# A change to a kernel

A Trainium2 kernel in raw Bass. Each change is traced through the code before it is run; then its result is given, and at the end why.

## The inputs

From the reference program:

~~~python
kernel_name = 'mk_conv_attn_hybrid_d2_conv_nchw384_r4_2e5aeb'
~~~

The reference program's inputs, by name, type and shape:

~~~text
x: float32 [32, 96, 32, 32]
L0_conv_qkv_w: float32 [96, 288]
L0_conv_proj_w: float32 [96, 96]
L0_conv_proj_b: float32 [96]
L0_conv_ln_g: float32 [96]
L0_conv_ln_b: float32 [96]
L0_conv_fc1_w: float32 [96, 384]
L0_conv_fc1_b: float32 [384]
L0_conv_fc2_w: float32 [384, 96]
L0_conv_fc2_b: float32 [96]
L1_attn_Wk: float32 [96, 96]
L1_attn_Wq: float32 [96, 96]
L1_attn_Wv: float32 [96, 96]
L1_attn_Wp: float32 [96, 96]
L1_attn_bp: float32 [96]
L1_ffn_W1: float32 [384, 96]
L1_ffn_b1: float32 [384]
L1_ffn_W2: float32 [96, 384]
L1_ffn_b2: float32 [96]
~~~

## The kernel

This version passes the check below. Parts that the changes do not touch are left out, as marked.

~~~python
import concourse.bass as bass
from concourse import mybir
from contextlib import ExitStack
import math
FP32 = mybir.dt.float32
BF16 = mybir.dt.bfloat16
U32 = mybir.dt.uint32
ALU = mybir.AluOpType
ACT = mybir.ActivationFunctionType
AX = mybir.AxisListType
BATCH, C, SIDE = 32, 96, 32
L = SIDE * SIDE
P = 128
TILES = L // P
BANK = 512
HIDDEN = 4 * C
CHUNKS = HIDDEN // P
GN_CH = C // 32
LIN_HEADS, LIN_DIM = 8, C // 8
HEADS, HD = 6, C // 6
ROWS = L * C // HD
NHEADS = BATCH * HEADS
# ... lines 23 to 32 stand in the diff
    shape[axis] = n
    return ap.broadcast_to(shape)
def _above(sem_wait, sem, value):
    if not isinstance(value, int) or value > 0:
        sem_wait(sem, value)
def _constants(nc, ctx):
    def sb(name, shape, dt=FP32):
        return ctx.enter_context(nc.sbuf_tensor(name, shape, dt))
# ... lines 41 to 47 stand in the diff
    w["w_lin"] = sb("w_lin", [C, 4 * C])
    w["wq_t"] = sb("wq_t", [C, C])
    w["fc1"] = sb("fc1", [C, HIDDEN])
    w["fc1_bias"] = sb("fc1_bias", [P, CHUNKS])
    w["fc2"] = sb("fc2", [P, CHUNKS, C])
    w["proj"] = sb("proj", [C, C])
# ... lines 54 to 61 left out
def prepare(nc, w, A):
    ctx = ExitStack()
    with ctx:
        def sb(name, shape, dt=FP32):
            return ctx.enter_context(nc.sbuf_tensor(name, shape, dt))
        def sem(name):
            return ctx.enter_context(nc.semaphore(name))
# ... lines 69 to 94 left out
        bank = [ctx.enter_context(nc.psum_tensor(f"prep{i}", [P, BANK], FP32)) for i in range(8)]
# ... lines 96 to 119 left out
        with nc.Block() as block:
            @block.sync
            def _(sp):
                with nc.allow_non_contiguous_dma(reason="bias columns, once"):
                    for dst, src in loads:
                        sp.dma_start(dst, src).then_inc(loaded, 16)
                sp.wait_ge(loaded, 16 * NLOADS)
            @block.gpsimd
            def _(pool):
                def link(ins, n):
                    ins.then_inc(made, 1)
                    pool.wait_ge(made, n)
                link(pool.memset(w["ident"][:, :], 0.0), 1)
                link(pool.affine_select(out=w["ident"][:, :], in_=w["ident"][:, :], compare_op=ALU.not_equal,
                                        fill=1.0, base=0, pattern=[[-1, P]], channel_multiplier=1), 2)
                link(pool.memset(w["ident_bf"][:, :], 0.0), 3)
# ... lines 136 to 144 stand in the diff
                    v = w[name][:, :].rearrange("p (g d) -> p g d", d=size)
                    link(pool.memset(w[name][:, :], value), n + 1)
                    link(pool.affine_select(out=v, in_=v, compare_op=ALU.is_ge, fill=0.0, base=0,
                                            pattern=[[-size, C // size], [0, size]], channel_multiplier=1), n + 2)
                    link(pool.affine_select(out=v, in_=v, compare_op=ALU.is_ge, fill=0.0, base=size - 1,
                                            pattern=[[size, C // size], [0, size]], channel_multiplier=-1), n + 3)
                    n += 3
                link(pool.memset(w["centre"][:, :], -1.0 / C), n + 1)
                link(pool.affine_select(out=w["centre"][:, :], in_=w["centre"][:, :], compare_op=ALU.not_equal,
                                        fill=1.0 - 1.0 / C, base=0, pattern=[[-1, C]], channel_multiplier=1), n + 2)
                assert n + 2 == MADE
            @block.vector
            def _(dve):
                cnt = [0]
                def link(ins):
                    cnt[0] += 1
                    ins.then_inc(step, 1)
                    dve.wait_ge(step, cnt[0])
# ... lines 163 to 168 left out
                link(dve.tensor_scalar(g_fc1[:, :], fc1_raw[:, :], lng[:, 0:1], None, ALU.mult))
# ... lines 170 to 173 left out
                link(dve.tensor_copy(attn_raw[:, 3 * C:4 * C], w["ident"][0:C, 0:C]))
# ... lines 175 to 203 left out
            def _(pe):
                pe.wait_ge(step, 9)
                idn = w["ident"]
# ... lines 207 to 216 left out
                for k in range(CHUNKS):
                    mm = pe.transpose(bank[7][:, k * C:(k + 1) * C], w2_raw[:, k * P:(k + 1) * P], idn[0:C, 0:C])
                mm.then_inc(products, 1)
                pe.wait_ge(step, 20)
                for k in range(CHUNKS):
                    pe.matmul(bank[0][:, k * C:(k + 1) * C], fc2_t[:, k * P:(k + 1) * P], w["proj"][:, :],
# ... lines 223 to 234 stand in the diff
        for r in range(unroll):
            body(k * unroll + (first + r), r, k + first // unroll, lambda s: True)
    for i in range(last, items + stages - 1):
        peeled(i)
def _dmas(lap, slot, back, slots):
    return (lap + ((slot - back) // slots + 1)) * 16
def conv_block(nc, w, x_in, x1, rows):
    with ExitStack() as ctx:
        def sb(name, shape, dt=FP32):
            return ctx.enter_context(nc.sbuf_tensor("cb_" + name, shape, dt))
        def sem(name):
            return ctx.enter_context(nc.semaphore("cb_" + name))
        X = sb("x", [C, 2, L])
        XR = sb("x_again", [C, 2, L])
        X1 = sb("x1", [C, 2, L])
        XS = sb("xs", [C, 2, L])
# ... lines 251 to 254 left out
        QKV = sb("qkv", [P, 2, TILES, 4 * C])
        SQ = sb("squares", [P, TILES, 3 * C])
        NS = sb("norm_sums", [P, TILES, 16])
        NR = sb("norm_roots", [P, 2, TILES, 16])
        VS = sb("var_sums", [P, TILES])
# ... lines 260 to 262 left out
        KH = sb("k_hat", [P, 2, TILES, C])
        XN = sb("xn", [P, 2, TILES, C])
# ... lines 265 to 270 left out
        OH = sb("o_hat", [P, TILES, C])
        AM = sb("attn_matrix", [C, C])
        MM = sb("query_matrix", [C, C])
        XNT = sb("xn_t", [C, L])
        OHT = sb("o_hat_t", [C, L])
# ... lines 276 to 286 left out
        pq, pt, pf, po = (ctx.enter_context(nc.psum_tensor("cb_ps_" + n, [P, 2 * BANK], FP32))
                          for n in ("qkv", "turn", "hidden", "out"))
        KV, M_, G_ = po[0:C, 0:C], po[0:C, C:2 * C], po[0:C, 2 * C:2 * C + 3]
# ... lines 290 to 298 left out
        S = {n: sem(n) for n in names}
        def halves(ps):
            return ps[:, :].rearrange("p (a n) -> p a n", a=2)[:, :, 0:4 * C]
        with nc.Block() as block:
            @block.sync
            def _(sp):
                def body(i, r, lap, on):
                    if on(-1):
                        _above(sp.wait_ge, S["xs_ready"], i)
                        sp.dma_start(X[:, (r + 1) % 2, :], x_in[i + 1]).then_inc(x_loaded[(r + 1) % 2], 16)
                    if on(3):
                        _above(sp.wait_ge, S["x1_ready"], i - 4)
                        sp.dma_start(XR[:, (r + 1) % 2, :], x_in[i - 3]).then_inc(xr_loaded[(r + 1) % 2], 16)
                    if on(4):
                        sp.wait_ge(S["x1_ready"], i - 3)
                        sp.dma_start(x1[i - 4], X1[:, r, :]).then_inc(x1_stored[r], 16)
                    if on(7):
                        sp.wait_ge(S["low_ready"], i - 6)
# ... lines 317 to 320 left out
                for r in range(2):
                    sp.wait_ge(x1_stored[r], 16 * (BATCH // 2))
                    sp.wait_ge(rows_stored[r], 16 * (BATCH // 2))
            @block.vector
            def _(dve):
                def body(i, r, lap, on):
# ... lines 327 to 413 left out
            def _(pool):
                def body(i, r, lap, on):
# ... lines 416 to 443 left out
            def _(act):
                def body(i, r, lap, on):
# ... lines 446 to 452 left out
                    if on(5):
                        act.wait_ge(S["a_sums"], i - 4)
                        act.activation(AVR[:, :], AVS[:, :], ACT.Sqrt, bias=w["eps"][:, 0:1],
                                       scale=1.0 / C).then_inc(S["a_roots"], 1)
# ... lines 457 to 475 left out
                    if on(0):
                        act.wait_ge(S["gn_var"], i + 1)
                        act.activation(GV[:, 1:2], GV[:, 0:1], ACT.Sqrt, bias=w["eps"][0:C, 0:1],
                                       scale=-1.0).then_inc(S["gn_std"], 1)
                    if on(1):
                        act.wait_ge(S["norm_sums"], i)
                        act.activation(VR[:, :], VS[:, :], ACT.Sqrt, bias=w["eps"][:, 0:1],
                                       scale=1.0 / C).then_inc(S["norm_roots"], 1)
# ... lines 484 to 501 left out
            def _(pe):
# ... lines 503 to 508 left out
                def body(i, r, lap, on):
                    q = (r + 1) % 2
                    if on(2):
                        pe.wait_ge(S["xn_ready"], i - 1)
                        _above(pe.wait_ge, S["oht_ready"], i - 3)
                        for t in range(TILES):
                            mm = pe.transpose(pt[0:C, t * P:(t + 1) * P], XN[:, r, t, :], w["ident"][:, :])
# ... lines 516 to 519 left out
                    if on(2):
                        for t in range(TILES):
                            mm = pe.matmul(KV, KH[:, r, t, :], QKV[:, r, t, 2 * C:3 * C], start=(t == 0),
                                           stop=(t == TILES - 1))
                        mm.then_inc(S["kv_done"], 1)
# ... lines 525 to 543 left out
                    if on(3):
# ... lines 545 to 547 left out
                        for t in range(TILES):
                            mm = pe.transpose(pt[0:C, t * P:(t + 1) * P], OH[:, t, :], w["ident"][:, :])
                        mm.then_inc(S["oht_psum"], 1)
# ... lines 551 to 554 left out
                    if on(3):
                        if on(2):
                            pe.wait_ge(S["m_ready"], i - 1)
                        for a in range(2):
# ... lines 559 to 564 left out
                            mm = pe.matmul(po[0:C, half], w["proj"][:, :], OHT[:, half], start=False, stop=True)
                        mm.then_inc(S["out_done"], 1)
# ... lines 567 to 579 left out
                    if on(2):
                        pe.wait_ge(S["m_ready"], i - 1)
                        pe.wait_ge(S["hid_ready"], 6 * (i - 1))
                        for t in range(TILES):
                            c0 = (t // 4) * BANK + (t % 4) * C
                            mm = pe.matmul(pf[:, c0:c0 + C], XS[:, r, t * P:(t + 1) * P], MM[:, :], start=True,
                                           stop=True)
                        mm.then_inc(S["u_done"], 1)
                _pipeline(pe, body, BATCH, 7, 2)
# ... lines 589 to 594 left out
def _quarter(qb):
    half = TILES // 2
    return qb if qb < half else TILES - 1 - qb
def causal_attention(nc, w, rows, att):
    scale = C ** -0.5
    UNITS = _score_units()
    NU = len(UNITS)
    DIAG = 2
    HALF = TILES // 2
    WIDE = NU - DIAG
    SLOTS = 6
    BATCHES = {4: (0, 1, 2, 3, 4), 8: (5, 6, 7, 8)}
    QBANKS, KBANKS = 4, 2
    QUNITS = [(qb, k0, min(BANK, (qb + 1) * P - k0)) for qb in range(TILES)
              for k0 in range(0, (qb + 1) * P, BANK)]
    NQ = len(QUNITS)
    QSTEP = [0, 1, 2, 2, 3, 4, 5, 6, 6, 6, 7, 8]
# ... lines 612 to 618 stand in the diff
            return ctx.enter_context(nc.sbuf_tensor("at_" + name, shape, dt))
        def pb(name, shape, dt=FP32):
            return ctx.enter_context(nc.psum_tensor("at_ps_" + name, shape, dt))
        def sem(name):
            return ctx.enter_context(nc.semaphore("at_" + name))
        ST = sb("stacks", [P, SLOTS, TILES, PACK], U32)
        SPREAD = sb("spread", [P, SLOTS, 2, TILES, P], BF16)
        TURNED = sb("turned", [P, SLOTS, 2, TILES, P], BF16)
        V = sb("v", [P, SLOTS, TILES, VW])
        KT = TURNED[:, :, 0, :, :].rearrange("p s t n -> p s (t n)")
        QT = TURNED[:, :, 1, :, :].rearrange("p s t n -> p s (t n)")
        MX = sb("unit_max", [P, 2, TILES, 2])
        NM = sb("neg_max", [P, TILES])
        MP = sb("max_parts", [P, 2, P], BF16)
        MT = sb("max_rows", [2 * TILES, 2, P], BF16)
# ... lines 634 to 643 stand in the diff
        bank = pb("turn", [P, BANK])
        max_ps = bank[:, 2 * P:2 * P + P // 2].bitcast(BF16)
        out_ps = bank[:, 0:2 * P].rearrange("p (t d) -> p t d", d=VW)
        loaded = [sem(f"loaded{i}") for i in range(SLOTS)]
        stored = [sem(f"stored{i}") for i in range(SLOTS)]
# ... lines 649 to 658 stand in the diff
                def body(i, r, lap, on):
                    if on(0):
                        _above(sp.wait_ge, S["spread"], i)
                        sp.dma_start(ST[:, r, :, :], src[i]).then_inc(loaded[r], 16)
                    if on(1):
                        q = (r - 1) % SLOTS
                        if not on(0):
                            sp.wait_ge(S["spread"], i)
                        sp.dma_start_transpose(TURNED[:, q, :, :, :].rearrange("p m t n -> p (m t) n"),
                                               SPREAD[:, q, :, :, :].rearrange("p m t n -> p (m t n)")
                                               ).then_inc(turned_in[q], 16)
                    if on(6):
                        q = (r - 6) % SLOTS
                        sp.wait_ge(S["out_ready"], i - 5)
                        sp.dma_start(dst[i - 6][:, 0:HALF, :], AT[:, q, 0:HALF, :]).then_inc(stored[q], 16)
                        sp.dma_start(dst[i - 6][:, HALF:TILES, :], AT[:, q, TILES - 1:HALF - 1:-1, :]
                                     ).then_inc(stored[q], 16)
                _pipeline(sp, body, NHEADS, 7, SLOTS)
                for r in range(SLOTS):
                    sp.wait_ge(stored[r], 2 * 16 * (NHEADS // SLOTS))
            @block.gpsimd
            def _(pool):
                pool.memset(V[:, :, :, HD:VW], 0.0).then_inc(S["zeros_set"], 1)
                pool.wait_ge(S["zeros_set"], 1)
                pool.memset(V[:, :, :, HD:HD + 1], 1.0)
                pool.memset(SPREAD[:, :, :, :, STACK:P], 0.0).then_inc(S["ends_set"], 1)
# ... lines 685 to 688 left out
                def body(i, r, lap, on):
                    if on(0):
                        pool.wait_ge(loaded[r], _dmas(lap, r, 0, SLOTS))
                        _above(pool.wait_ge, S["values"], NU * (i - SLOTS + 1))
                        _above(pool.wait_ge, turned_in[r], _dmas(lap, r, SLOTS, SLOTS))
# ... lines 694 to 708 left out
                    if on(4):
                        slot = (r - 4) % SLOTS
                        pool.wait_ge(S["probs"], NU * (i - 4) + DIAG)
                        pool.tensor_tensor(TICK[:, slot % 2:slot % 2 + 1], ONE[:, :, 0], ONE[:, :, 0], ALU.mult)
                        blocks = DP[:, slot % 2, :, :].rearrange("p u (t n) -> p (u t) n", n=P)
                        pool.affine_select(out=blocks, in_=blocks, compare_op=ALU.is_ge, fill=0.0, base=0,
                                           pattern=[[0, TILES], [1, P]], channel_multiplier=-1
                                           ).then_inc(S["masked"], 1)
                _pipeline(pool, body, NHEADS, 7, SLOTS)
            @block.tensor
            def _(pe):
                def turn_max(h, slot, first):
                    pe.wait_ge(S["max_parts"], h + 1)
                    _above(pe.wait_ge, S["out_ready"], h - 2)
                    if first:
                        _above(pe.wait_ge, S["max_copied"], h)
                    pe.transpose(max_ps[:, :], MP[:, slot % 2, :], w["ident_bf"][:, :]
                                 ).then_inc(S["max_turned"], 1)
                def turn_out(h, turned):
                    pe.wait_ge(S["out_copied"], h + 1)
                    _above(pe.wait_ge, S["out_ready"], h)
                    if turned:
                        pe.wait_ge(S["max_copied"], h + 3)
                    for a in range(2):
                        mm = pe.transpose(bank[:, a * P:(a + 1) * P], OT[:, a * P:(a + 1) * P], w["ident"][:, :])
                    mm.then_inc(S["out_turned"], 1)
                def query_scores(h, r, lap, u):
                    slot = (r - 2) % SLOTS
                    qb, k0, n = QUNITS[u]
# ... lines 738 to 749 stand in the diff
                    _above(pe.wait_ge, S["probs"], NU * h + u - KBANKS + 1)
                    bank_k, c0 = (slot * NU + u) % KBANKS, 0
                    for kb, q0, n in UNITS[u]:
                        mm = pe.matmul(pk[:, bank_k, c0:c0 + n * P], KT[:, slot, kb * P:(kb + 1) * P],
                                       QT[:, slot, q0 * P:(q0 + n) * P], start=(c0 == 0), stop=True,
                                       skip_group_check=True)
                        c0 += n * P
                    mm.then_inc(S["k_scores"], 1)
                def values(h, slot, v):
# ... lines 759 to 761 left out
                    else:
                        pe.wait_ge(S["probs"], NU * h + u + 1)
                    if v == 0:
                        _above(pe.wait_ge, S["out_copied"], h)
                    probs = DP[:, slot % 2, u, :] if u < DIAG else PR[:, slot % 2, u - DIAG, :]
                    c0 = 0
                    for kb, q0, n in UNITS[u]:
                        for qb in range(q0, q0 + n):
                            row, col = VW * _quarter(qb), P * (qb // HALF)
                            mm = pe.matmul(pv[row:row + VW, col:col + P], V[:, slot, kb, :],
                                           probs[:, c0:c0 + P],
                                           start=(v == 0), stop=True, skip_group_check=True)
                            c0 += P
                    mm.then_inc(S["values"], 1)
                def body(i, r, lap, on):
                    for u in range(NU):
                        if on(2):
                            for nq in range(NQ):
                                if QSTEP[nq] == u:
                                    query_scores(i - 2, r, lap, nq)
# ... lines 782 to 784 left out
                        if on(back) and v in BATCHES:
                            for x in BATCHES[v]:
                                values(i - back, (r - back) % SLOTS, x)
                        if u == OUT_TURN and on(5):
                            turn_out(i - 5, on(3))
                        back, k = 3 - (u - LAG) // NU, (u - LAG) % NU
                        if on(back):
                            key_scores(i - back, (r - back) % SLOTS, _dmas(lap, r, back, SLOTS), k)
                _pipeline(pe, body, NHEADS, 7, SLOTS)
            @block.scalar
# ... lines 795 to 800 stand in the diff
                            act.wait_ge(S["k_scores"], NU * h + k + 1)
                            if k < DIAG:
                                if k == 0:
                                    _above(act.wait_ge, S["values"], NU * (h - 1))
                                probs = DP[:, slot % 2, k, :]
                            else:
                                _above(act.wait_ge, S["values"], NU * (h - 2) + k - DIAG + 1)
                                probs = PR[:, slot % 2, k - DIAG, :]
                            act.activation(probs, pk[:, (slot * NU + k) % KBANKS, :], ACT.Exp,
                                           scale=scale).then_inc(S["probs"], 1)
                        if u == MAX_COPY and on(3):
                            act.wait_ge(S["max_turned"], i - 2)
                            _above(act.wait_ge, max_in[(r - 5) % SLOTS], _dmas(lap, r, 5, SLOTS))
                            act.activation(MT[:, (r - 3) % 2, :], max_ps[0:2 * TILES, :], ACT.Copy
                                           ).then_inc(S["max_copied"], 1)
                            q = (r - 3) % SLOTS
                            act.wait_ge(S["max_copied"], i - 2)
                            act.dma_start(QT[STACK:STACK + 2, q, :], MT[:, q % 2, :]).then_inc(max_in[q], 16)
                        if u == OUT_COPY and on(5):
                            act.wait_ge(S["values"], NU * (i - 4))
                            act.activation(OT[:, :], pv[:, :], ACT.Copy).then_inc(S["out_copied"], 1)
# ... lines 822 to 845 stand in the diff
                        dve.tensor_reduce(NM[:, :], MX[:, r % 2, :, :], AX.X, ALU.max,
                                          negate=True).then_inc(S["head_max"], 1)
                        dve.wait_ge(S["head_max"], i - 1)
                        _above(dve.wait_ge, S["max_turned"], i - 3)
                        dve.tensor_copy(MP[:, r % 2, 0:TILES], NM[:, :]).then_inc(S["max_high"], 1)
# ... lines 851 to 857 stand in the diff
    LAG = GB
    OUT_LAG = 2 * GB + 1
    QP, QT = C // 3, L // 4
    SLOTS = GB + 1
    with ExitStack() as ctx:
        def sb(name, shape, dt=FP32):
# ... lines 864 to 870 stand in the diff
        SQ = sb("squares", [P, TILES, C + 1])
        MINUS_HALF = sb("minus_half", [P, TILES])
        VS = sb("var_sums", [P, TILES])
        SCALE = sb("scale", [P, TILES])
        XN = sb("xn", [P, TILES, C])
        XNT = sb("xn_t", [C + 1, L])
        Y1 = sb("hidden", [P, SLOTS, CHUNKS, L])
        Y2 = sb("ffn", [P, SLOTS, 3, QT])
        XR = sb("x2_again", [P, 4, 3, QT])
        OUT = sb("out", [P, 4, 3, QT])
# ... lines 881 to 884 left out
        pt, py, pc, pf = (ctx.enter_context(nc.psum_tensor("ff_ps_" + n, [P, 2 * BANK], FP32))
                          for n in ("turn", "out", "centred", "hidden"))
        xc = pc[:, :].rearrange("p (a n) -> p a n", a=2)[:, :, 0:4 * C]
        row_ps, spread_ps = pc[0:1, BANK - P:BANK], pc[:, 2 * BANK - 1:2 * BANK]
        a_loaded = [sem(f"att_loaded{i}") for i in range(2)]
        x_loaded = [sem(f"x1_loaded{i}") for i in range(2)]
        x2_stored = [sem(f"x2_stored{i}") for i in range(3)]
# ... lines 892 to 898 stand in the diff
        def quarters(dram):
            return dram.rearrange("(b c) (q t) -> q c b t", c=QP, t=QT)
        with nc.Block() as block:
# ... lines 902 to 908 stand in the diff
                load(1)
                with nc.allow_non_contiguous_dma(reason="bias columns, once"):
                    for q in range(4):
                        sp.dma_start(B2[q * QP:(q + 1) * QP, :], b2.rearrange("(b c) -> c b", c=QP)
                                     ).then_inc(b2_loaded, 16)
# ... lines 914 to 920 stand in the diff
                        sp.dma_start(x2[n] if n < FULL else y_out[n], X2[:, n % 3, :]).then_inc(x2_stored[n % 3], 16)
                    m = s + 2
                    if 0 <= m < FULL:
                        _above(sp.wait_ge, S["out_ready"], m - 3)
                        sp.wait_ge(x2_stored[m % 3], 16 * (m // 3 + 1))
                        for q in range(4):
                            sp.dma_start(XR[q * QP:(q + 1) * QP, m % 4, :, :], quarters(x2[m])[q]
                                         ).then_inc(xr_loaded[m % 4], 16)
                    if s >= 0:
                        sp.wait_ge(S["out_ready"], s + 1)
                        for q in range(4):
                            sp.dma_start(quarters(y_out[s])[q], OUT[q * QP:(q + 1) * QP, s % 4, :, :]
                                         ).then_inc(stored[s % 4], 16)
                for i in range(3):
                    sp.wait_ge(x2_stored[i], 16 * len(range(i, BATCH, 3)))
                for i in range(4):
                    sp.wait_ge(stored[i], 64 * len(range(i, FULL, 4)))
            @block.tensor
            def _(pe):
                pe.wait_ge(S["ones_set"], 2)
                def hidden(n, k):
                    for a in range(2):
                        _above(pe.wait_ge, S["y1_copied"], 6 * n + 2 * k + a - 1)
                        pe.matmul(pf[:, a * BANK:(a + 1) * BANK], w["w1"][:, k * P:(k + 1) * P],
                                  XNT[:, a * BANK:(a + 1) * BANK], start=True, stop=True).then_inc(S["y1_psum"], 1)
                def row_of_maxima(M, g, name, all_name):
                    pe.wait_ge(S[name], 2 * g + 1)
                    pe.transpose(row_ps, M[:, g, 0:1], w["ident"][:, :]).then_inc(S[all_name], 1)
# ... lines 949 to 951 left out
                for r in range(-2, FULL + LAG + 1):
                    n, m, s = r + 2, r + 1, r - LAG
                    if 0 <= r < FULL:
                        pe.wait_ge(S["xn_ready"], r + 1)
                        pe.wait_ge(S["att_copied"], r + 2)
                        for t in range(TILES):
                            mm = pe.transpose(pt[0:C, t * P:(t + 1) * P], XN[:, t, :], w["ident"][:, :])
                        mm.then_inc(S["xn_turned"], 1)
                    if r >= GB and r % GB == 0 and r <= FULL:
                        spread_max(M1, r // GB - 1, "max1", "all_max1")
                    if 0 <= m < FULL:
                        pe.wait_ge(S["x2_ready"], m + 1)
                        for t in range(TILES):
                            if t == 4 and r >= GB and r % GB == 0:
                                pe.wait_ge(S["scale1"], 2 * (r // GB) - 1)
                            if t == 4 and r >= OUT_LAG and r % GB == 1:
                                pe.wait_ge(S["scale2"], 2 * (r // GB) - 3)
                            c0 = (t // 4) * BANK + (t % 4) * C
                            mm = pe.matmul(pc[:, c0:c0 + C], X2[:, m % 3, t * P:(t + 1) * P], w["centre"][:, :],
                                           start=True, stop=True)
                        mm.then_inc(S["xc_done"], 1)
                    if 0 <= r < FULL:
# ... lines 974 to 983 stand in the diff
                    if n < BATCH:
                        pe.wait_ge(S["att_copied"], n + 1)
                        _above(pe.wait_ge, S["x2_ready"], n)
                        _above(pe.wait_ge, S["y2_ready"], s)
                        for a in range(2):
                            half = slice(a * BANK, (a + 1) * BANK)
                            mm = pe.matmul(py[0:C, half], w["wp"][:, :], AT[:, half], start=True, stop=True)
                        mm.then_inc(S["y_done"], 1)
                    if 0 <= r < FULL:
                        hidden(r, 2)
                    if r >= 2 * GB and r % GB == 0:
                        if m < FULL:
                            pe.wait_ge(S["xn_ready"], m + 1)
                        row_of_maxima(M2, r // GB - 2, "max2", "all_max2")
                    if 0 <= s < FULL:
                        pe.wait_ge(S["x2_ready"], min(n + 1, BATCH))
                        _above(pe.wait_ge, S["y2_ready"], s)
                        for k in range(CHUNKS):
                            pe.wait_ge(S["h_ready"], 3 * s + k + 1)
                            for b in range(3):
                                for q in range(4):
                                    mm = pe.matmul(py[q * QP:(q + 1) * QP, b * QT:(b + 1) * QT],
                                                   w["w2"][:, k, b * QP:(b + 1) * QP],
                                                   Y1[:, s % SLOTS, k, q * QT:(q + 1) * QT], start=(k == 0 and b != 1),
                                                   stop=(k == CHUNKS - 1), skip_group_check=True)
                        mm.then_inc(S["y2_psum"], 1)
                    if r % GB == GB - 1 and 0 <= r < FULL:
                        if m < FULL:
                            pe.wait_ge(S["xn_ready"], m + 1)
# ... lines 1013 to 1016 left out
            def _(act):
                act.wait_ge(b2_loaded, 64)
                def copies(n, k):
                    for a in range(2):
                        act.wait_ge(S["y1_psum"], 6 * n + 2 * k + a + 1)
                        act.activation(Y1[:, n % SLOTS, k, a * BANK:(a + 1) * BANK], pf[:, a * BANK:(a + 1) * BANK],
                                       ACT.Copy).then_inc(S["y1_copied"], 1)
                def gelu(s, k):
                    g = s // GB
                    act.wait_ge(S["scale1"], 2 * g + 2)
                    act.activation(Y1[:, s % SLOTS, k, :], Y1[:, s % SLOTS, k, :], ACT.Gelu,
                                   scale=M1[:, g, 3:4]).then_inc(S["gelu"], 1)
                for r in range(-2, FULL + LAG + 1):
                    n, m, s = r + 2, r + 1, r - LAG
                    if 0 <= r < FULL:
                        act.wait_ge(S["xn_turned"], r + 1)
                        act.activation(XNT[0:C, :], pt[0:C, :], ACT.Copy).then_inc(S["xnt_ready"], 1)
                    if 0 <= s - 1 < FULL:
                        act.wait_ge(S["y2_psum"], s)
                        _above(act.wait_ge, S["out_ready"], s - SLOTS)
# ... lines 1037 to 1040 left out
                    if 0 <= m < FULL:
                        act.wait_ge(S["xc_done"], m + 1)
                        act.activation(SQ[:, :, 0:C].rearrange("p (a t) c -> p a t c", a=2),
                                       xc.rearrange("p a (t c) -> p a t c", c=C), ACT.Square, scale=C ** -0.5).then_inc(S["squares"], 1)
                    if 0 <= r < FULL:
                        copies(r, 0)
                    if n < BATCH:
                        act.wait_ge(S["att_turned"], n + 1)
                        _above(act.wait_ge, S["y_done"], n)
                        act.activation(AT[:, :], pt[0:C, :], ACT.Copy).then_inc(S["att_copied"], 1)
# ... lines 1051 to 1062 left out
            @block.gpsimd
            def _(pool):
                def cap(o):
                    pool.wait_ge(S["scale2"], 2 * (o // GB) + 2)
                    pool.tensor_scalar(Y2[:, o % SLOTS, :, :], Y2[:, o % SLOTS, :, :], M2[:, o // GB, 3:4], LIMIT,
                                       ALU.mult, ALU.min).then_inc(S["limited"], 1)
# ... lines 1069 to 1082 stand in the diff
                    cap(o)
            @block.vector
            def _(dve):
# ... lines 1086 to 1091 stand in the diff
                def max_of_row(M, g, name, all_name):
                    dve.wait_ge(S[all_name], 2 * g + 1)
                    dve.tensor_reduce(M[0:1, g, 1:2], row_ps, AX.X, ALU.max).then_inc(S[name], 1)
                def group_scale(M, g, all_name, scale_name):
                    dve.wait_ge(S[all_name], 2 * g + 2)
                    dve.tensor_scalar(M[:, g, 2:3], spread_ps, QEPS, 1.0 / QB, ALU.add, ALU.mult
                                      ).then_inc(S[scale_name], 1)
                    dve.wait_ge(S[scale_name], 2 * g + 1)
                    dve.reciprocal(M[:, g, 3:4], M[:, g, 2:3]).then_inc(S[scale_name], 1)
# ... lines 1101 to 1104 left out
                def peak1(n, k):
                    dve.wait_ge(S["y1_copied"], 6 * n + 2 * k + 2)
                    c = CHUNKS * (n % GB) + k
                    dve.tensor_reduce(G1[:, n // GB % 2, c:c + 1], Y1[:, n % SLOTS, k, :], AX.X, ALU.max,
                                      apply_absolute_value=True).then_inc(S["y1_max"], 1)
                for r in range(-2, FULL + OUT_LAG):
                    n, m, s, o = r + 2, r + 1, r - LAG, r - OUT_LAG
# ... lines 1112 to 1119 left out
                    if 0 <= s - 1 < FULL:
                        dve.wait_ge(S["y2_ready"], s)
                        dve.tensor_reduce(G2[:, (s - 1) // GB % 2, (s - 1) % GB:(s - 1) % GB + 1],
                                          Y2[:, (s - 1) % SLOTS, :, :].rearrange("p b t -> p (b t)"), AX.X, ALU.max,
# ... lines 1124 to 1126 left out
                    if 0 <= m < FULL:
                        dve.wait_ge(S["squares"], m + 1)
                        _above(dve.wait_ge, S["scale"], m)
                        dve.tensor_reduce(VS[:, :], SQ[:, :, :], AX.X, ALU.add).then_inc(S["var_sums"], 1)
                        if 0 <= r < FULL:
                            peak1(r, 0)
                        dve.wait_ge(S["scale"], m + 1)
                        _above(dve.wait_ge, S["xn_turned"], m)
                        for a in range(2):
                            ins = dve.tensor_tensor(XN[:, 4 * a:4 * a + 4, :],
                                                    xc[:, a, :].rearrange("p (t c) -> p t c", c=C),
                                                    _bcast(SCALE[:, 4 * a:4 * a + 4], 2, C), ALU.mult)
                        ins.then_inc(S["xn_ready"], 1)
                    elif 0 <= r < FULL:
                        peak1(r, 0)
                    if n < BATCH:
                        dve.wait_ge(S["y_done"], n + 1)
                        dve.wait_ge(x_loaded[n % 2], 16 * (n // 2 + 1))
                        _above(dve.wait_ge, x2_stored[n % 3], 16 * (n // 3))
                        _above(dve.wait_ge, S["xc_done"], min(n - 2, FULL))
# ... lines 1147 to 1152 stand in the diff
                    if 0 <= r < FULL:
                        peak1(r, 1)
                        peak1(r, 2)
                        if r % GB == GB - 1:
                            column_of_maxima(M1, r // GB, G1, "y1_max", 3 * (r + 1), "max1")
                    if 0 <= s < FULL and s % GB == 0:
# ... lines 1159 to 1161 left out
                    if o >= 0:
                        if FULL - GB <= o < FULL - 2:
                            dve.wait_ge(S["scale2"], 2 * (o // GB) + 2)
                            dve.tensor_scalar(Y2[:, o % SLOTS, :, :], Y2[:, o % SLOTS, :, :], M2[:, o // GB, 3:4], LIMIT,
                                              ALU.mult, ALU.min).then_inc(S["limited_late"], 1)
# ... lines 1167 to 1169 left out
                        dve.wait_ge(xr_loaded[o % 4], 64 * (o // 4 + 1))
                        _above(dve.wait_ge, stored[o % 4], 64 * (o // 4))
                        dve.scalar_tensor_tensor(out=OUT[:, o % 4, :, :], in0=Y2[:, o % SLOTS, :, :], scalar=-LIMIT,
                                                 in1=XR[:, o % 4, :, :], op0=ALU.max, op1=ALU.add
                                                 ).then_inc(S["out_ready"], 1)
def build(nc, A, out):
# ... lines 1176 to 1182 stand in the diff
        w = _constants(nc, ctx)
        prepare(nc, w, A)
        conv_block(nc, w, x_in, x1, rows)
        causal_attention(nc, w, rows, att)
        project_and_ffn(nc, w, att, x1, x2, y_out, A["L1_ffn_b2"])
_INS = ['x', 'L0_conv_qkv_w', 'L0_conv_proj_w', 'L0_conv_proj_b', 'L0_conv_ln_g', 'L0_conv_ln_b',
        'L0_conv_fc1_w', 'L0_conv_fc1_b', 'L0_conv_fc2_w', 'L0_conv_fc2_b', 'L1_attn_Wk', 'L1_attn_Wq',
        'L1_attn_Wv', 'L1_attn_Wp', 'L1_attn_bp', 'L1_ffn_W1', 'L1_ffn_b1', 'L1_ffn_W2', 'L1_ffn_b2']
def kernel(**inputs):
# ... lines 1192 to 1197 left out
    for name in _INS:
        a = _np.ascontiguousarray(inputs[name])
        arrays[f"in_{name}_dram"] = a
        args[name] = nc.dram_tensor(f"in_{name}_dram", a.shape, _mybir.dt.from_np(a.dtype), kind="ExternalInput").ap()
    out = nc.dram_tensor("out_0_dram", (BATCH, C, SIDE, SIDE), _mybir.dt.from_np(_np.dtype("float32")),
                         kind="ExternalOutput").ap()
# ... lines 1204 to 1206 left out
~~~

## The check

Each version is built for the chip and then run in the instruction-level simulator with its race detector on. The run must end, and the outputs must be finite and agree with the reference within bounds. A version can fail by a data race, a semaphore race, a deadlock, NaN or inf, wrong values, a read of memory that it has not written, or a refusal by the build. The simulator fills memory that was never written with NaN and refuses most reads of bytes that still belong to an earlier tile.

## Change 1, to the kernel above

~~~diff
--- before.py
+++ after.py
@@ -23,10 +23,12 @@
 PW = 3 * HD // 2
 PACK = PW + HD + PW
 STACK = 6 * HD
+HS = HD + 1
 GROUPS = 5
 GB = BATCH // GROUPS
 QB, QEPS = 128.0, 1e-5
 NEG = -1.0e30
+LOWEST = -3.0e38
 def _bcast(ap, axis, n):
     ap = ap.unsqueeze(axis)
     shape = list(ap.shape)
@@ -41,7 +43,7 @@
     w = {}
     w["ident"] = sb("ident", [P, P])
     w["ident_bf"] = sb("ident_bf", [P, P], BF16)
-    w["mask_queries"] = sb("mask_queries", [P, P], BF16)
+    w["mask_queries"] = sb("mask_queries", [P, BANK])
     w["centre"] = sb("centre", [C, C])
     w["group_mean"] = sb("group_mean", [C, C])
     w["head_blocks"] = sb("head_blocks", [C, C])
@@ -136,9 +138,9 @@
                 link(pool.affine_select(out=w["ident_bf"][:, :], in_=w["ident_bf"][:, :], compare_op=ALU.not_equal,
                                         fill=1.0, base=0, pattern=[[-1, P]], channel_multiplier=1), 4)
                 link(pool.memset(w["mask_queries"][:, :], 0.0), 5)
-                link(pool.affine_select(out=w["mask_queries"][:, :], in_=w["mask_queries"][:, :],
-                                        compare_op=ALU.is_ge, fill=NEG, base=0, pattern=[[-1, P]],
-                                        channel_multiplier=1), 6)
+                last = w["mask_queries"][:, BANK - P:BANK]
+                link(pool.affine_select(out=last, in_=last, compare_op=ALU.is_ge, fill=NEG, base=0,
+                                        pattern=[[-1, P]], channel_multiplier=1), 6)
                 n = 6
                 for name, size, value in (("group_mean", GN_CH, 1.0 / GN_CH),
                                           ("head_blocks", LIN_DIM, 1.0 / math.pi)):
@@ -223,12 +225,16 @@
                               start=True, stop=True)
                 pe.matmul(bank[1][0:C, 0:GROUPS], ones1[:, 0:C], s1[:, :], start=True, stop=True)
                 pe.matmul(bank[2][:, 0:GROUPS], ones2[:, :], sp2[:, :], start=True, stop=True).then_inc(products, 1)
-def _pipeline(eng, body, items, stages, unroll, ahead=0):
+def _pipeline(eng, body, items, stages, unroll, ahead=0, looped=True):
     first = -(-(stages + 2) // unroll) * unroll
     count = (items - ahead - first) // unroll
     last = first + count * unroll
     def peeled(i):
         body(i, i % unroll, i // unroll, lambda s: 0 <= i - s < items)
+    if not looped:
+        for i in range(-ahead, items + stages - 1):
+            peeled(i)
+        return
     for i in range(-ahead, first):
         peeled(i)
     with eng.Fori(0, count) as k:
@@ -612,7 +618,7 @@
     LAG = 11
     VALUES_LAG = 14
     MAX_TURN, MAX_COPY, OUT_COPY, OUT_TURN = 2, 3, 3, 8
-    OUT_QUNIT = 11
+    OUT_STORE = 0
     VW = 32
     with ExitStack() as ctx:
         def sb(name, shape, dt=FP32):
@@ -634,10 +640,10 @@
         PR = sb("probs", [P, 2, WIDE, BANK])
         DP = sb("diag_probs", [P, 2, DIAG, BANK])
         TICK = sb("tick", [P, 2])
-        RC = sb("recip", [P, TILES])
+        MASKED = sb("masked_scores", [P, TILES, BANK], BF16)
         ONE = sb("one", [P, 1, 1])
         OT = sb("out_t", [P, 2 * P])
-        AT = sb("att", [P, SLOTS, TILES, HD])
+        AT = sb("att", [P, SLOTS, TILES, HS])
         pq = pb("queries", [P, QBANKS, BANK])
         pk = pb("keys", [P, KBANKS, BANK])
         pv = pb("values", [P, 2 * P])
@@ -649,10 +655,10 @@
         turned_in = [sem(f"turned_in{i}") for i in range(SLOTS)]
         max_in = [sem(f"max_in{i}") for i in range(SLOTS)]
         names = ("zeros_set one_set ends_set parts_set max_set masked spread q_scores unit_max head_max max_high max_parts max_turned "
-                 "max_copied k_scores probs values out_copied out_turned recip out_ready").split()
+                 "max_copied k_scores probs values out_copied out_turned out_ready").split()
         S = {n: sem(n) for n in names}
         src = rows.rearrange("b l (j n) -> (b l j) n", n=PACK).rearrange("(h t p) n -> h p t n", t=TILES, p=P)
-        dst = att.rearrange("b l (j d) -> (b l j) d", d=HD).rearrange("(h t p) d -> h p t d", t=TILES, p=P)
+        dst = att.rearrange("b l (j d) -> (b l j) d", d=HS).rearrange("(h t p) d -> h p t d", t=TILES, p=P)
         with nc.Block() as block:
             @block.sync
             def _(sp):
@@ -738,12 +744,8 @@
                     if u == 0:
                         pe.wait_ge(turned_in[slot], _dmas(lap, r, 2, SLOTS))
                     _above(pe.wait_ge, S["unit_max"], NQ * h + u - QBANKS + 1)
-                    mm = pe.matmul(pq[:, u % QBANKS, 0:n], QT[0:STACK, slot, qb * P:(qb + 1) * P],
-                                   KT[0:STACK, slot, k0:k0 + n], start=True, stop=True)
-                    if k0 + n == (qb + 1) * P:
-                        mm = pe.matmul(pq[:, u % QBANKS, n - P:n], w["ident_bf"][:, :], w["mask_queries"][:, :],
-                                       start=False, stop=True, skip_group_check=True)
-                    mm.then_inc(S["q_scores"], 1)
+                    pe.matmul(pq[:, u % QBANKS, 0:n], QT[0:STACK, slot, qb * P:(qb + 1) * P],
+                              KT[0:STACK, slot, k0:k0 + n], start=True, stop=True).then_inc(S["q_scores"], 1)
                 def key_scores(h, slot, lands, u):
                     if u == 0:
                         pe.wait_ge(max_in[slot], lands)
@@ -795,6 +797,12 @@
             def _(act):
                 def body(i, r, lap, on):
                     for u in range(NU):
+                        if u == OUT_STORE and on(6):
+                            q = (r - 6) % SLOTS
+                            act.wait_ge(S["out_turned"], i - 5)
+                            _above(act.wait_ge, stored[q], 2 * _dmas(lap, r, 6 + SLOTS, SLOTS))
+                            act.activation(AT[:, q, :, :], out_ps[:, :, 0:HS], ACT.Copy
+                                           ).then_inc(S["out_ready"], 1)
                         back, k = 3 - (u - LAG) // NU, (u - LAG) % NU
                         if on(back):
                             h, slot = i - back, (r - back) % SLOTS
@@ -822,24 +830,24 @@
                 _pipeline(act, body, NHEADS, 7, SLOTS)
             @block.vector
             def _(dve):
-                dve.memset(MX[:, :, :, :], -3.0e38).then_inc(S["max_set"], 1)
+                dve.memset(MX[:, :, :, :], LOWEST).then_inc(S["max_set"], 1)
                 dve.memset(MP[:, :, :], 0.0).then_inc(S["parts_set"], 1)
                 dve.wait_ge(S["max_set"], 1)
                 dve.wait_ge(S["parts_set"], 1)
                 def body(i, r, lap, on):
-                    for u, (qb, k0, n) in enumerate(QUNITS):
-                        if u == OUT_QUNIT and on(5):
-                            q = (r - 5) % SLOTS
-                            dve.wait_ge(S["out_turned"], i - 4)
-                            dve.reciprocal(RC[:, :], out_ps[:, :, HD]).then_inc(S["recip"], 1)
-                            dve.wait_ge(S["recip"], i - 4)
-                            _above(dve.wait_ge, stored[q], 2 * _dmas(lap, r, 5 + SLOTS, SLOTS))
-                            dve.tensor_tensor(AT[:, q, :, :], out_ps[:, :, 0:HD], _bcast(RC[:, :], 2, HD),
-                                              ALU.mult).then_inc(S["out_ready"], 1)
-                        if on(2):
-                            dve.wait_ge(S["q_scores"], NQ * (i - 2) + u + 1)
-                            dve.tensor_reduce(MX[:, r % 2, qb, k0 // BANK:k0 // BANK + 1], pq[:, u % QBANKS, 0:n], AX.X,
-                                              ALU.max).then_inc(S["unit_max"], 1)
+                    if on(2):
+                        for u, (qb, k0, n) in enumerate(QUNITS):
+                            peak = MX[:, r % 2, qb, k0 // BANK:k0 // BANK + 1]
+                            if k0 + n == (qb + 1) * P:
+                                dve.wait_ge(S["q_scores"], NQ * (i - 2) + u + 1)
+                                dve.tensor_tensor_reduce(
+                                    out=MASKED[:, qb, 0:n], in0=pq[:, u % QBANKS, 0:n],
+                                    in1=w["mask_queries"][:, BANK - n:BANK], scale=1.0, scalar=LOWEST,
+                                    op0=ALU.add, op1=ALU.max, accum_out=peak).then_inc(S["unit_max"], 1)
+                            else:
+                                dve.wait_ge(S["q_scores"], NQ * (i - 2) + u + 1)
+                                dve.tensor_reduce(peak, pq[:, u % QBANKS, 0:n], AX.X,
+                                                  ALU.max).then_inc(S["unit_max"], 1)
                     if on(2):
                         dve.wait_ge(S["unit_max"], NQ * (i - 1))
                         _above(dve.wait_ge, S["max_parts"], i - 2)
@@ -851,7 +859,7 @@
                         dve.wait_ge(S["max_high"], i - 1)
                         dve.tensor_tensor(MP[:, r % 2, TILES:2 * TILES], NM[:, :], MP[:, r % 2, 0:TILES],
                                           ALU.subtract).then_inc(S["max_parts"], 1)
-                _pipeline(dve, body, NHEADS, 7, SLOTS)
+                _pipeline(dve, body, NHEADS, 7, SLOTS, looped=False)
 def project_and_ffn(nc, w, att, x1, x2, y_out, b2):
     LIMIT = QB - QEPS
     FULL = GROUPS * GB
@@ -864,7 +872,9 @@
             return ctx.enter_context(nc.sbuf_tensor("ff_" + name, shape, dt))
         def sem(name):
             return ctx.enter_context(nc.semaphore("ff_" + name))
-        AR = sb("att_rows", [P, 2, TILES, C])
+        AR = sb("att_rows", [P, 2, TILES * HEADS, HS])
+        RC = sb("recip", [P, TILES * HEADS])
+        AN = sb("att_scaled", [P, TILES, C])
         X1 = sb("x1", [C, 2, L])
         AT = sb("att_t", [C, L])
         X2 = sb("x2", [C, 3, L])
@@ -892,7 +902,7 @@
         xr_loaded = [sem(f"x2_again_loaded{i}") for i in range(4)]
         stored = [sem(f"stored{i}") for i in range(4)]
         b2_loaded = sem("b2_loaded")
-        names = ("ones_set half_set att_turned att_copied y_done x2_ready xc_done squares var_sums scale xn_ready "
+        names = ("ones_set half_set att_recip att_scaled att_turned att_copied y_done x2_ready xc_done squares var_sums scale xn_ready "
                  "xn_turned xnt_ready y1_psum y1_copied y1_max max1 all_max1 scale1 gelu h_ready y2_psum y2_ready "
                  "y2_max max2 all_max2 scale2 limited limited_late out_ready").split()
         S = {n: sem(n) for n in names}
@@ -902,7 +912,8 @@
             @block.sync
             def _(sp):
                 def load(n):
-                    sp.dma_start(AR[:, n % 2, :, :], att[n].rearrange("(t p) c -> p t c", p=P)
+                    sp.dma_start(AR[:, n % 2, :, :].rearrange("p (t j) d -> p t (j d)", j=HEADS),
+                                 att[n].rearrange("(t p) c -> p t c", p=P)
                                  ).then_inc(a_loaded[n % 2], 16)
                     sp.dma_start(X1[:, n % 2, :], x1[n]).then_inc(x_loaded[n % 2], 16)
                 load(0)
@@ -914,7 +925,7 @@
                 for r in range(-2, FULL + OUT_LAG):
                     n, s = r + 2, r - OUT_LAG
                     if n < BATCH:
-                        sp.wait_ge(S["att_turned"], n + 1)
+                        sp.wait_ge(S["att_scaled"], n + 1)
                         sp.wait_ge(S["x2_ready"], n + 1)
                         if n + 2 < BATCH:
                             load(n + 2)
@@ -974,10 +985,10 @@
                         pe.wait_ge(S["xnt_ready"], r + 1)
                         hidden(r, 0)
                     if n < BATCH:
-                        pe.wait_ge(a_loaded[n % 2], 16 * (n // 2 + 1))
+                        pe.wait_ge(S["att_scaled"], n + 1)
                         _above(pe.wait_ge, S["att_copied"], n)
                         for t in range(TILES):
-                            mm = pe.transpose(pt[0:C, t * P:(t + 1) * P], AR[:, n % 2, t, :], w["ident"][:, :])
+                            mm = pe.transpose(pt[0:C, t * P:(t + 1) * P], AN[:, t, :], w["ident"][:, :])
                         mm.then_inc(S["att_turned"], 1)
                     if 0 <= r < FULL:
                         hidden(r, 1)
@@ -1069,14 +1080,22 @@
                 pool.memset(MINUS_HALF[:, :], -0.5).then_inc(S["half_set"], 1)
                 pool.memset(SQ[:, :, C:C + 1], 1e-5).then_inc(S["half_set"], 1)
                 pool.wait_ge(S["half_set"], 2)
-                for r in range(-1, FULL + OUT_LAG):
-                    m, o = r + 1, r - OUT_LAG
+                def scale_rows(n):
+                    pool.wait_ge(S["att_recip"], n + 1)
+                    _above(pool.wait_ge, S["att_turned"], n)
+                    pool.tensor_tensor(AN[:, :, :].rearrange("p t (j d) -> p (t j) d", d=HD), AR[:, n % 2, :, 0:HD],
+                                       _bcast(RC[:, :], 2, HD), ALU.mult).then_inc(S["att_scaled"], 1)
+                scale_rows(0)
+                for r in range(-2, FULL + OUT_LAG):
+                    n, m, o = r + 2, r + 1, r - OUT_LAG
                     if 0 <= o < FULL - GB and o % GB == 0:
                         cap(o)
                     if 0 <= m < FULL:
                         pool.wait_ge(S["var_sums"], m + 1)
                         _above(pool.wait_ge, S["xn_ready"], m)
                         pool.tensor_tensor(SCALE[:, :], VS[:, :], MINUS_HALF[:, :], ALU.pow).then_inc(S["scale"], 1)
+                    if n + 1 < BATCH:
+                        scale_rows(n + 1)
                     if 0 <= o + 1 < FULL - GB and (o + 1) % GB:
                         cap(o + 1)
                 for o in (FULL - 2, FULL - 1):
@@ -1086,6 +1105,11 @@
                 dve.memset(ROW[:, :], 1.0).then_inc(S["ones_set"], 1)
                 dve.memset(XNT[C:C + 1, :], 1.0).then_inc(S["ones_set"], 1)
                 dve.wait_ge(S["half_set"], 2)
+                def row_scales(n):
+                    dve.wait_ge(a_loaded[n % 2], 16 * (n // 2 + 1))
+                    _above(dve.wait_ge, S["att_scaled"], n)
+                    dve.reciprocal(RC[:, :], AR[:, n % 2, :, HD]).then_inc(S["att_recip"], 1)
+                row_scales(0)
                 def column_of_maxima(M, g, maxima, peak, count, name):
                     dve.wait_ge(S[peak], count)
                     dve.tensor_reduce(M[:, g, 0:1], maxima[:, g % 2, :], AX.X, ALU.max).then_inc(S[name], 1)
@@ -1147,6 +1171,8 @@
                         dve.scalar_tensor_tensor(out=X2[:, n % 3, :], in0=py[0:C, :], scalar=w["bp"][:, 0:1],
                                                  in1=X1[:, n % 2, :], op0=ALU.add, op1=ALU.add
                                                  ).then_inc(S["x2_ready"], 1)
+                    if n + 1 < BATCH:
+                        row_scales(n + 1)
                     if 0 <= s < FULL and s % GB == 0:
                         limit(s, 0)
                         limit(s, 1)
@@ -1176,7 +1202,7 @@
     x1 = nc.dram_tensor("x_after_conv", [BATCH, C, L], FP32, kind="Internal").ap()
     rows = nc.dram_tensor("qkv_rows", [BATCH, L, HEADS * PACK], U32, kind="Internal").ap()
     x2 = nc.dram_tensor("x_after_attention", [BATCH, C, L], FP32, kind="Internal").ap()
-    att = nc.dram_tensor("attention_rows", [BATCH, L, C], FP32, kind="Internal").ap()
+    att = nc.dram_tensor("attention_rows", [BATCH, L, HEADS * HS], FP32, kind="Internal").ap()
     x_in = A["x"].rearrange("b c h w -> b c (h w)")
     y_out = out.rearrange("b c h w -> b c (h w)")
     with ExitStack() as ctx:
~~~

### Trace

1. Hunks in order.
 - New constants `HS` = 17 and `LOWEST`.
 - `mask_queries` goes from bf16 [128,128] to fp32 [128,512], with the triangle in its last 128 columns.
 - `_pipeline` gains `looped`.
 - In attention, `OUT_QUNIT` gives way to `OUT_STORE` = 0, `RC` gives way to `MASKED`, `AT` rows grow to 17, and semaphore `recip` goes.
 - The mask matmul leaves PE. ACT gains the copy of `out_ps` into `AT`. DVE loses the output block and uses `tensor_tensor_reduce` on diagonal units, unrolled.
 - In the FFN, `AR` is reshaped and `RC`, `AN`, `att_recip` and `att_scaled` are new. SP and PE waits change, Pool gains `scale_rows` and DVE gains `row_scales`.
 - DRAM `att` widens to 102 columns.

2. Mask columns. QUNITS gives one unit for each qb 0..3 and two for each qb 4..7, so NQ = 12. Diagonal units have n = 128, 256, 384, 512 for either group. `in1=w["mask_queries"][:, BANK - n:BANK]` ends at column 512, so the triangle meets keys qb*128 onward. Partition p is the query and `[[-1, P]]` keeps p-j >= 0 at 0, the same orientation as the old identity product. Memset 5 fills all 512 columns and select 6 is linked behind it. The counter stays at n = 6, so `MADE` is undisturbed.

3. The new DVE instruction. in0 is fp32 PSUM, in1 is fp32 SBUF, the output is bf16 SBUF and the accumulator is a [P,1] fp32 slice of `MX`. The Trainium skill allows at most one PSUM tensor input, and there is one. A narrow dtype is restricted for PSUM writes, and this output is in SBUF. The bf16 output holds -1e30 without overflow. The max starts at -3.0e38, which is below every score. Were the max taken from rounded sums, only a common softmax shift would move, and it cancels in the quotient.

4. Does `MASKED` get overwritten without order? Within one head each diagonal unit owns its own `qb` plane. Between heads DVE executes `dve.wait_ge(S["unit_max"], NQ * (i - 1))`, which covers all twelve. `MX` alternates by r % 2, and its old reader finished before `dve.wait_ge(S["head_max"], i - 1)` passed. No overlap remains.

5. `pq` banks. PE now uses one matmul per unit with start=True and waits for unit_max >= NQ*h+u-3. For h = 0, u = 4 that is 1, so bank 0 was read. At h = 1, u = 0 it is 9, so unit 8 (bank 0) is done. DVE counts one increment per unit in both branches. Dropping the mask matmul leaves exactly one q_scores increment.

6. Unrolled DVE. i runs 0..197 with integer waits. i = 2 is head 0 and waits q_scores 1..12; i = 193 is head 191, up to 2304. Other engines count the same totals, looped with first = 12, count = 30, last = 192.

7. `out_ps` shares a bank with `max_ps`. Can ACT's store meet a PE write? `turn_out(i-6)` is in PE body i-1 at u = 8. ACT body i at u = 0 waits out_turned >= i-5, then reads. The `turn_max` call site is left out, but `max_copied` >= i-2 on ACT at `on(3)` places it at head i-3. It waits out_ready >= h-2 = i-5, which is head i-6 stored. The next `turn_out(i-5)` waits out_ready >= i-5, plus max_copied >= i-2 while on(3). At i = 6: turned 1, ready 1, both met. In the tail, i = 197: ACT waits out_turned 192, which PE body 196 supplies. The bank alternates cleanly, with ACT as both readers.

8. Can that new ACT wait deadlock? BATCHES lists values 0..8, so NU = 9. ACT body i-1 at u = 8 waits on key scores that PE issues after `turn_out` in its own u = 8. Therefore when ACT enters body i, PE has already passed that turn. PE's `turn_out` in body i-1 needs out_copied (ACT u = 3) and out_ready (ACT u = 0), both earlier in body i-1. In the tail, the `turn_out` of PE body 196 needs only out_copied 192 and out_ready 191, from ACT bodies 196 and 196 at u = 0. No cycle.

9. `AT` slot reuse. q = (i-6)%6, and the previous occupant is head i-12. `2 * _dmas(lap, r, 12, 6)` at i = 12 is 2*(2-2+1)*16 = 32, both halves of head 0's store. At i = 11: (5-12)//6 = -2 with lap 1 gives 0, skipped. At i = 197, lap 32, r 5: 31 stores, 992, which is heads 5, 11, .., 185. SP stores only after out_ready i-5. Closed by the `_above(act.wait_ge, stored[q], ...)` line.

10. Layout. V column 16 is 1, so `out_ps[:, :, 16]` is the row sum. The batch flattens as l*6+j with d = 17, matching 6*17 = 102 columns. `AR[p, t*6+j, d]` equals att[n, t*128+p, j*17+d]. `AN` as "p (t j) d" has strides 96 and 16, a legal merge to stride 16. RC [128,48] broadcasts to [128,48,16], so shapes agree. All Pool operands are in SBUF, as the engine requires.

11. FFN hazards. DVE waits a_loaded, then `_above(dve.wait_ge, S["att_scaled"], n)` before overwriting RC. Pool waits att_recip n+1 (which carries the load) and att_turned n before overwriting AN. PE waits att_scaled n+1. SP reloads slot n%2 after att_scaled n+1, which follows both AR readers. The removed PE wait on a_loaded is replaced, since PE no longer reads AR.

12. FFN deadlock, first trips. Pool starts with `scale_rows(0)` after row_scales(0): att_scaled 1. r = -2: PE turns 0, DVE makes x2_ready 1, then row_scales(1) needs a_loaded[1] = 16 (initial load) and att_scaled 1. Pool takes scale_rows(1) with att_recip 2 and att_turned 1. r = -1: DVE needs load(2), issued after att_scaled 1 and x2_ready 1; Pool first supplies scale for m = 0.

13. Middle trip r = 13, with GB = 6 and OUT_LAG = 13: Pool begins with cap(0), needing scale2 2. Its prior scale_rows(15) needed only DVE and PE at r = 12. DVE's row_scales(16) needs att_scaled 16 (Pool r = 12) and load(16), which SP issues at r = 12 after x2_ready 15. The out_ready wait SP met before that concerns an earlier trip. cap(1) follows scale_rows(16), whose suppliers precede the DVE output at r = 14. Lines 1112 to 1119 are left out, so early DVE waits there cannot be checked. Last: r = 28 gives n+1 = 31; later trips skip, and SP's final wait att_scaled 32 is met.

14. Space. The FFN's printed buffers total 176,832 bytes per partition: Y1 86,016, Y2 21,504, XR and OUT 24,576, X2 12,288, X1 8,192, AR 6,528 and the rest. Constants are about 13 KB and unseen ones small, so the total stays clear of 208 KiB by far more than 5 KiB. Attention is about 118 KB plus constants. conv_block grows by 1,792 bytes only.

15. Weighing. No fault follows from the printed lines. The riskiest new access is ACT's read of `out_ps` in the bank PE also fills with maxima, closed by `_above(pe.wait_ge, S["out_ready"], h - 2)`. The remaining risk is the builder's view of `tensor_tensor_reduce` with a bf16 output, and the unseen waits. The forecast is a pass.

Verdict before the run: it passes the check (chance of passing: 79 in 100).

### Result

The version passed the check.

## Why change 1 passed

A near version failed with a data race:

~~~text
RaceCondition: Single-core race (core 0)
WRITE(at_masked_scores) without proper synchronization with prior op WRITE(at_masked_scores) which is DVE instruction #826, but this WRITE is only synchronized with DVE instructions through #825.
[cut]
~~~

From that version to this one:

~~~diff
--- before.py
+++ after.py
@@ -641,5 +641,5 @@
         DP = sb("diag_probs", [P, 2, DIAG, BANK])
         TICK = sb("tick", [P, 2])
-        MASKED = sb("masked_scores", [P, BANK], BF16)
+        MASKED = sb("masked_scores", [P, TILES, BANK], BF16)
         ONE = sb("one", [P, 1, 1])
         OT = sb("out_t", [P, 2 * P])
@@ -840,8 +840,7 @@
                             peak = MX[:, r % 2, qb, k0 // BANK:k0 // BANK + 1]
                             if k0 + n == (qb + 1) * P:
-                                dve.wait_ge(S["max_set"], 1)
                                 dve.wait_ge(S["q_scores"], NQ * (i - 2) + u + 1)
                                 dve.tensor_tensor_reduce(
-                                    out=MASKED[:, 0:n], in0=pq[:, u % QBANKS, 0:n],
+                                    out=MASKED[:, qb, 0:n], in0=pq[:, u % QBANKS, 0:n],
                                     in1=w["mask_queries"][:, BANK - n:BANK], scale=1.0, scalar=LOWEST,
                                     op0=ALU.add, op1=ALU.max, accum_out=peak).then_inc(S["unit_max"], 1)
~~~

The delicate place is the scratch output of `tensor_tensor_reduce`, which nothing reads but every diagonal unit writes. In the near version all of them wrote `MASKED[:, 0:n]`. The waits there were on `max_set`, met once at the start, and on `q_scores`. PE issues unit u after `unit_max` reaches NQ * h + u - 3, so `q_scores` proves only that units up to u - 4 finished on DVE. Diagonal units are u = 0, 1, 2, 3, 5, 7, 9, 11, at most two apart inside a head, so the previous write was never covered. The message says this: a WRITE of `at_masked_scores` against DVE instruction #826, synchronized only through #825. The pair is likely two successive diagonal units.

The passing version writes `out=MASKED[:, qb, 0:n]`, one plane per diagonal unit. The same plane returns only with the next head, twelve units later, after `dve.wait_ge(S["unit_max"], NQ * (i - 1))` has covered all twelve. The removed `max_set` wait still stands before `body`.

The deciding rule comes from the message: program order on DVE does not order two overlapping writes, and a wait or an explicit drain must cover the earlier one. Whether the near version would harm a chip run is not run; no printed line reads that scratch.

The trace in hindsight. The forecast was right. Step 4 decided it: it asked whether `MASKED` is overwritten without order, gave each unit its own `qb` plane, and named the `unit_max` wait between heads, which is what the near version's message bears out. Recounted: NQ = 12, 2304, 32 and 992 for `stored`, 176,832 bytes. One clause of step 13 is false, without effect on the verdict: it speaks of an `out_ready` wait that SP met before `load(16)`. At r = 12 SP has met none, since `s >= 0` first holds at r = 13 and `m - 3` is not yet above 0.

The result settles the builder's acceptance of `tensor_tensor_reduce` with a bf16 output (step 15), and for the simulator the unseen waits of step 13. Step 7 placed the `turn_max` call by inference, since its call site is left out. Step 15 ranked the `out_ps` bank as riskiest, while the near version broke at the scratch.

To carry over. When a fused DVE reduction adds an output that nobody reads, treat that output as a real write: for each pair of writes to the same bytes, find the completion wait that covers the earlier one, and count how far a producer's bank-recycling wait reaches back.
